# Limiting the number of row scatters in flight in the expert dispatch on the GpSimd queue

A Trainium2 kernel in raw Bass, reviewed for correctness before it was run.

## The reference

~~~python
import numpy as np
import jax
import jax.numpy as jnp
def _softmax(x, axis=-1):
    return jax.nn.softmax(x, axis=axis)
def _gelu(x):
    return jax.nn.gelu(x, approximate=True)
def _silu(x):
    return jax.nn.silu(x)
def _sigmoid(x):
    return jax.nn.sigmoid(x)
def _layernorm(x, axis=-1, eps=1e-05):
    m = jnp.mean(x, axis=axis, keepdims=True)
    v = jnp.var(x, axis=axis, keepdims=True)
    return (x - m) / jnp.sqrt(v + eps)
def _scatter_add(tgt, idx, src, axis=0):
    return tgt.at[idx].add(src)
def _segment_sum(src, seg, n):
    return jax.ops.segment_sum(src, seg, n)
kernel_name = 'mk_perceiver_d1_seqx_r4_dbbf55'
def setup_inputs(seed: int=0):
    np.random.seed(seed)
    _w = jnp.asarray
    def _rec_inputs():
        import jax
        import jax.numpy as jnp
        _rk = jax.random.key(seed)
        x = 7.22e-05 + 1 * jax.random.normal(jax.random.fold_in(_rk, 1), (32, 64, 256), jnp.float32)
        _lenS = 64 - jax.random.randint(jax.random.fold_in(_rk, 7), (32,), 0, max(1, 64 // 4) + 1, jnp.int32)
        _lenS2 = 1601 - jax.random.randint(jax.random.fold_in(_rk, 8), (32,), 0, max(1, 1601 // 4) + 1, jnp.int32)
        _ctx_1024P = jax.random.normal(jax.random.fold_in(_rk, 11), (32, 16, 256), jnp.float32)
        _ctx_1024c = jax.random.dirichlet(jax.random.fold_in(_rk, 511), 0.3 * jnp.ones((16,), jnp.float32), (32, 1601))
        _ctx_1024t = jnp.einsum('bsk,bkd->bsd', _ctx_1024c, _ctx_1024P)
        _ctx_1024t = _ctx_1024t * jax.lax.rsqrt(jnp.mean(jnp.square(_ctx_1024t)) + 1e-12) * 0.953939
        ctx_1024 = 4.13588e-05 + 0.999923 * (_ctx_1024t + 0.3 * jax.random.normal(jax.random.fold_in(_rk, 611), (32, 1601, 256), jnp.float32))
        return (x, ctx_1024)
    x, ctx_1024 = _rec_inputs()
    def _L0_xattn_setup():
        import jax, jax.numpy as jnp
        import numpy as np
        LN_EPS = 1e-05
        key = jax.random.key(seed)
        ks = jax.random.split(key, 12)
        B, S, D = (4, 512, 256)
        s = 1.0 / np.sqrt(D)
        return {'query': jax.random.normal(ks[0], (B, S, D), jnp.float32), 'key_in': jax.random.normal(ks[1], (B, S, D), jnp.float32), 'value': jax.random.normal(ks[2], (B, S, D), jnp.float32), 'Wq': jax.random.normal(ks[3], (D, D), jnp.float32) * s, 'bq': jax.random.normal(ks[4], (D,), jnp.float32) * s, 'Wk': jax.random.normal(ks[5], (D, D), jnp.float32) * s, 'bk': jax.random.normal(ks[6], (D,), jnp.float32) * s, 'Wv': jax.random.normal(ks[7], (D, D), jnp.float32) * s, 'bv': jax.random.normal(ks[8], (D,), jnp.float32) * s, 'gamma': jnp.ones((D,), jnp.float32), 'beta': jnp.zeros((D,), jnp.float32)}
    _L0_xattn_all = _L0_xattn_setup()
    _L0_xattn_in = {k: v for k, v in _L0_xattn_all.items() if k in ('Wq', 'bq', 'Wk', 'bk', 'Wv', 'bv', 'gamma', 'beta')}
    del _L0_xattn_all
    def _L0_attn_setup():
        import jax, jax.numpy as jnp
        import numpy as np
        D = 256
        H = 16
        S = 2
        MAX_LEN = 512
        HEAD_DIM = D // H // S
        DV = D // H
        SCALING = (D // H) ** (-0.5)
        key = jax.random.key(seed)
        k1, k2, k3, k4, k5, k6 = jax.random.split(key, 6)
        L, B = (2046, 4)
        input_tensor = jax.random.normal(k1, (L, B, D), dtype=jnp.float32)
        w_kv = jax.random.normal(k2, (MAX_LEN // S, MAX_LEN), dtype=jnp.float32) / np.sqrt(MAX_LEN)
        w_q = jax.random.normal(k3, (D // S, D), dtype=jnp.float32) / np.sqrt(D)
        b_q = jax.random.normal(k4, (D // S,), dtype=jnp.float32) * 0.01
        w_out = jax.random.normal(k5, (D, D), dtype=jnp.float32) / np.sqrt(D)
        b_out = jax.random.normal(k6, (D,), dtype=jnp.float32) * 0.01
        return {'input_tensor': input_tensor, 'w_kv': w_kv, 'w_q': w_q, 'b_q': b_q, 'w_out': w_out, 'b_out': b_out}
    _L0_attn_all = _L0_attn_setup()
    _L0_attn_in = {k: v for k, v in _L0_attn_all.items() if k in ('w_kv', 'w_q', 'b_q', 'w_out', 'b_out')}
    del _L0_attn_all
    def _L0_ffn_setup():
        import jax, jax.numpy as jnp
        import numpy as np
        DIM = 256
        EXPERT_DIM = 128
        N_EXPERTS = 16
        TOPK = 2
        SHARED_HIDDEN = EXPERT_DIM * TOPK
        B, T = (4, 256)
        def _moe_forward(x, router_w, router_bias, up_proj, gate_proj, down_proj, sh_gate, sh_up, sh_down):
            Bb, Tt, D = x.shape
            flat = x.reshape(Bb * Tt, D)
            N = flat.shape[0]
            logits = flat @ router_w.T
            topk_scores, topk_idx = jax.lax.top_k(logits + router_bias, TOPK)
            topk_scores = jax.nn.softmax(topk_scores, axis=-1)
            combine = jnp.zeros((N, N_EXPERTS), flat.dtype)
            combine = combine.at[jnp.arange(N)[:, None], topk_idx].add(topk_scores)
            up_all = jnp.einsum('nd,kde->nke', flat, up_proj)
            gate_all = jnp.einsum('nd,kde->nke', flat, gate_proj)
            hidden = jax.nn.silu(gate_all) * up_all
            down_all = jnp.einsum('nke,ked->nkd', hidden, down_proj)
            out = jnp.einsum('nk,nkd->nd', combine, down_all)
            sh_hidden = jax.nn.silu(flat @ sh_gate.T) * (flat @ sh_up.T)
            out = out + sh_hidden @ sh_down.T
            return out.reshape(Bb, Tt, D)
        key = jax.random.key(seed)
        ks = jax.random.split(key, 9)
        std = 0.02
        return {'x': jax.random.normal(ks[0], (B, T, DIM), jnp.float32), 'router_w': jax.random.normal(ks[1], (N_EXPERTS, DIM), jnp.float32) * std, 'router_bias': jnp.zeros((N_EXPERTS,), jnp.float32), 'up_proj': jax.random.normal(ks[2], (N_EXPERTS, DIM, EXPERT_DIM), jnp.float32) * std, 'gate_proj': jax.random.normal(ks[3], (N_EXPERTS, DIM, EXPERT_DIM), jnp.float32) * std, 'down_proj': jax.random.normal(ks[4], (N_EXPERTS, EXPERT_DIM, DIM), jnp.float32) * std, 'sh_gate': jax.random.normal(ks[5], (SHARED_HIDDEN, DIM), jnp.float32) * std, 'sh_up': jax.random.normal(ks[6], (SHARED_HIDDEN, DIM), jnp.float32) * std, 'sh_down': jax.random.normal(ks[7], (DIM, SHARED_HIDDEN), jnp.float32) * std}
    _L0_ffn_all = _L0_ffn_setup()
    _L0_ffn_in = {k: v for k, v in _L0_ffn_all.items() if k in ('router_w', 'router_bias', 'up_proj', 'gate_proj', 'down_proj', 'sh_gate', 'sh_up', 'sh_down')}
    del _L0_ffn_all
    return {'x': x, 'ctx_1024': ctx_1024, 'L0_xattn_Wq': _L0_xattn_in['Wq'], 'L0_xattn_bq': _L0_xattn_in['bq'], 'L0_xattn_Wk': _L0_xattn_in['Wk'], 'L0_xattn_bk': _L0_xattn_in['bk'], 'L0_xattn_Wv': _L0_xattn_in['Wv'], 'L0_xattn_bv': _L0_xattn_in['bv'], 'L0_xattn_gamma': _L0_xattn_in['gamma'], 'L0_xattn_beta': _L0_xattn_in['beta'], 'L0_attn_w_kv': _L0_attn_in['w_kv'], 'L0_attn_w_q': _L0_attn_in['w_q'], 'L0_attn_b_q': _L0_attn_in['b_q'], 'L0_attn_w_out': _L0_attn_in['w_out'], 'L0_attn_b_out': _L0_attn_in['b_out'], 'L0_ffn_router_w': _L0_ffn_in['router_w'], 'L0_ffn_router_bias': _L0_ffn_in['router_bias'], 'L0_ffn_up_proj': _L0_ffn_in['up_proj'], 'L0_ffn_gate_proj': _L0_ffn_in['gate_proj'], 'L0_ffn_down_proj': _L0_ffn_in['down_proj'], 'L0_ffn_sh_gate': _L0_ffn_in['sh_gate'], 'L0_ffn_sh_up': _L0_ffn_in['sh_up'], 'L0_ffn_sh_down': _L0_ffn_in['sh_down']}
def reference(x, ctx_1024, L0_xattn_Wq, L0_xattn_bq, L0_xattn_Wk, L0_xattn_bk, L0_xattn_Wv, L0_xattn_bv, L0_xattn_gamma, L0_xattn_beta, L0_attn_w_kv, L0_attn_w_q, L0_attn_b_q, L0_attn_w_out, L0_attn_b_out, L0_ffn_router_w, L0_ffn_router_bias, L0_ffn_up_proj, L0_ffn_gate_proj, L0_ffn_down_proj, L0_ffn_sh_gate, L0_ffn_sh_up, L0_ffn_sh_down):
    import jax
    import jax.numpy as jnp
    def _L0_xattn_ref(query, key_in, value, Wq, bq, Wk, bk, Wv, bv, gamma, beta):
        import jax, jax.numpy as jnp
        import numpy as np
        LN_EPS = 1e-05
        q = jnp.einsum('bsd,df->bsf', query, Wq) + bq
        k = jnp.einsum('bsd,df->bsf', key_in, Wk) + bk
        v = jnp.einsum('bsd,df->bsf', value, Wv) + bv
        attn = jnp.einsum('bqd,bkd->bqk', q, k)
        probs = jax.nn.softmax(attn, axis=-1)
        result = jnp.einsum('bqk,bkd->bqd', probs, v)
        x = result + query
        mu = jnp.mean(x, axis=-1, keepdims=True)
        var = jnp.mean((x - mu) ** 2, axis=-1, keepdims=True)
        return (x - mu) * jax.lax.rsqrt(var + LN_EPS) * gamma + beta
    def _L0_attn_ref(input_tensor, w_kv, w_q, b_q, w_out, b_out):
        import jax, jax.numpy as jnp
        import numpy as np
        D = 256
        H = 16
        S = 2
        MAX_LEN = 512
        HEAD_DIM = D // H // S
        DV = D // H
        SCALING = (D // H) ** (-0.5)
        L, B, _ = input_tensor.shape
        P = L // S + 1
        X = jnp.transpose(input_tensor, (1, 0, 2))
        q = X @ w_q.T + b_q
        Wp = w_kv.T[:L, :P]
        v = jnp.einsum('bld,lp->bdp', X, Wp)
        k = jnp.einsum('blc,lp->bcp', q, Wp)
        q = q * SCALING
        qh = q.reshape(B, L, H, HEAD_DIM).transpose(0, 2, 1, 3)
        kh = k.reshape(B, HEAD_DIM, H, P).transpose(0, 2, 1, 3)
        vh = v.reshape(B, DV, H, P).transpose(0, 2, 3, 1)
        attn = jnp.einsum('bhld,bhdp->bhlp', qh, kh)
        attn = jax.nn.softmax(attn.astype(jnp.float32), axis=-1).astype(attn.dtype)
        out = jnp.einsum('bhlp,bhpd->bhld', attn, vh)
        out = out.transpose(0, 2, 3, 1).reshape(B, L, D)
        out = out @ w_out.T + b_out
        return jnp.transpose(out, (1, 0, 2))
    def _L0_ffn_ref(x, router_w, router_bias, up_proj, gate_proj, down_proj, sh_gate, sh_up, sh_down):
        import jax, jax.numpy as jnp
        import numpy as np
        DIM = 256
        EXPERT_DIM = 128
        N_EXPERTS = 16
        TOPK = 2
        SHARED_HIDDEN = EXPERT_DIM * TOPK
        B, T = (4, 256)
        def _moe_forward(x, router_w, router_bias, up_proj, gate_proj, down_proj, sh_gate, sh_up, sh_down):
            Bb, Tt, D = x.shape
            flat = x.reshape(Bb * Tt, D)
            N = flat.shape[0]
            logits = flat @ router_w.T
            topk_scores, topk_idx = jax.lax.top_k(logits + router_bias, TOPK)
            topk_scores = jax.nn.softmax(topk_scores, axis=-1)
            combine = jnp.zeros((N, N_EXPERTS), flat.dtype)
            combine = combine.at[jnp.arange(N)[:, None], topk_idx].add(topk_scores)
            up_all = jnp.einsum('nd,kde->nke', flat, up_proj)
            gate_all = jnp.einsum('nd,kde->nke', flat, gate_proj)
            hidden = jax.nn.silu(gate_all) * up_all
            down_all = jnp.einsum('nke,ked->nkd', hidden, down_proj)
            out = jnp.einsum('nk,nkd->nd', combine, down_all)
            sh_hidden = jax.nn.silu(flat @ sh_gate.T) * (flat @ sh_up.T)
            out = out + sh_hidden @ sh_down.T
            return out.reshape(Bb, Tt, D)
        return _moe_forward(x, router_w, router_bias, up_proj, gate_proj, down_proj, sh_gate, sh_up, sh_down)
    x = x + _L0_xattn_ref(_layernorm(x, axis=-1), ctx_1024, ctx_1024, L0_xattn_Wq, L0_xattn_bq, L0_xattn_Wk, L0_xattn_bk, L0_xattn_Wv, L0_xattn_bv, L0_xattn_gamma, L0_xattn_beta)
    x = x + _L0_attn_ref(_layernorm(x, axis=-1), L0_attn_w_kv, L0_attn_w_q, L0_attn_b_q, L0_attn_w_out, L0_attn_b_out)
    x = x + _L0_ffn_ref(_layernorm(x, axis=-1), L0_ffn_router_w, L0_ffn_router_bias, L0_ffn_up_proj, L0_ffn_gate_proj, L0_ffn_down_proj, L0_ffn_sh_gate, L0_ffn_sh_up, L0_ffn_sh_down)
    return x
_drawn_inputs = setup_inputs
def setup_inputs(seed=0):
    import zlib
    import numpy as np
    out = dict(_drawn_inputs(seed))
    spreads = {'L0_xattn_gamma': (1.0, 0.2),
     'L0_xattn_beta': (0.0, 0.1),
     'L0_ffn_router_bias': (0.0, 0.8)}
    factors = {'L0_xattn_bk': 8.0,
     'L0_attn_w_q': 7.409,
     'L0_attn_b_q': 8.0,
     'L0_attn_b_out': 8.0,
     'L0_ffn_router_w': 8.0,
     'L0_ffn_up_proj': 8.0,
     'L0_ffn_gate_proj': 8.0,
     'L0_ffn_down_proj': 8.0,
     'L0_ffn_sh_gate': 6.17,
     'L0_ffn_sh_up': 6.114,
     'L0_ffn_sh_down': 6.124}
    for name, (base, spread) in spreads.items():
        noise = np.random.default_rng([zlib.crc32(name.encode()), seed]).standard_normal(out[name].shape)
        drawn = base * np.exp(spread * noise) if base else spread * noise
        out[name] = jnp.asarray(drawn.astype(out[name].dtype))
    for name, factor in factors.items():
        out[name] = (out[name] * factor).astype(out[name].dtype)
    return out
~~~

## The kernel before

This version passed the check below.

Parts that the change does not touch are left out, as marked.

~~~python
from contextlib import ExitStack
import concourse.bass as bass
from concourse import mybir
def perceiver_layer(nc, t, out):
    fp32 = mybir.dt.float32
    i32 = mybir.dt.int32
    u32 = mybir.dt.uint32
    ALU = mybir.AluOpType
    ACT = mybir.ActivationFunctionType
    AX = mybir.AxisListType
    x_in, ctx_in = t["x"], t["ctx_1024"]
    NL, NB, D = x_in.shape
    KEYS = ctx_in.shape[1]
    P = 128
    DH = D // P
    TOK = NL * NB
    PAIRS = TOK // P
    KT = KEYS // P
    TAIL = KEYS - KT * P
    Q = 32
    QUADS = P // Q
    BLOCKS = D // Q
    SLAB = (KT + 1) * Q
    KW = [KT * Q + max(0, min(Q, TAIL - Q * a)) for a in range(QUADS)]
    EXPS = [(a, lo, hi) for a in range(QUADS) for lo, hi in ((0, KW[a] // Q * Q), (KW[a] // Q * Q, KW[a])) if lo < hi]
    KG = 4
    EARLY = 5
    KPARTS = [range(lo, min(lo + KG, KT + 1)) for lo in range(0, KT + 1, KG)]
    LN_EPS = 1e-5
    RING = 3
    QD = t["L0_attn_w_q"].shape[0]
    HEADS = 16
    HD = QD // HEADS
    DV = D // HEADS
    NP = NL // 2 + 1
    Q_SCALE = float(DV) ** -0.5
    NG = TOK // P
    GB = P // NL
    CHUNKS = (4, 5, 5, 2)
    ROWS = 4
    KV_RING = 4
    HG = 6
    GROUPS = [(h, min(HG, HEADS - h)) for h in range(0, HEADS, HG)]
    NE, _, HID = t["L0_ffn_up_proj"].shape
    TOPK = 2
    NK = NG * TOPK
    SLOTS = (TOPK * TOK + NE * (P - 1)) // P
    NOWHERE = TOPK * TOK
    ROW = D + 1
    cross = ExitStack()
    with cross:
        def sb(name, shape, dt=fp32):
            return cross.enter_context(nc.sbuf_tensor(name, shape, dt))
        def sem(name):
            return cross.enter_context(nc.semaphore(name))
        banks = cross.enter_context(nc.psum_tensor("banks", [P, 8 * 512], fp32))
        bank = [banks[:, 512 * n:512 * n + 512] for n in range(8)]
        q_dram = nc.dram_tensor("q_by_pair", [PAIRS, Q, BLOCKS * P], fp32).ap()
        mid = nc.dram_tensor("mid", [TOK, 2 * D], fp32).ap()
        rows_dram = nc.dram_tensor("rows_by_expert", [SLOTS * P, ROW], fp32).ap()
        y_dram = nc.dram_tensor("expert_out", [TOPK * TOK, D], fp32).ap()
        ident = sb("ident", [P, P])
        ones = sb("ones", [P, P])
        ring_mem = sb("ring", [P, RING * 2 * (KT + 1) * D])
        ring = ring_mem[:, :].rearrange("p (r b k c) -> p r b k c", r=RING, b=2, c=D)
        ctxT_mem = sb("ctxT", [P, BLOCKS * 2 * SLAB])
        ctxT = ctxT_mem[:, :].rearrange("p (c b k) -> p c b k", c=BLOCKS, b=2)
        prob_mem = sb("prob", [P, 2 * (KT + 1) * P])
        prob = prob_mem[:, 0:(KT + 1) * P]
        probT = prob_mem[:, (KT + 1) * P:].rearrange("p (k q) -> p k q", q=P)
        x_all = sb("x_all", [P, PAIRS, D])
        xn_mem = sb("xn_all", [P, PAIRS * ROW])
        xn_all = xn_mem[:, 0:PAIRS * D].rearrange("p (i c) -> p i c", c=D)
        qT_mem = sb("qT_all", [P, DH * TOK])
        q_rep = qT_mem[:, 0:RING * BLOCKS * P].rearrange("p (r c s) -> p r c s", r=RING, c=BLOCKS)
        q_stage = [mem.rearrange("p (i d s) -> p i d s", i=4, d=DH)
                   for mem in (qT_mem[:, RING * BLOCKS * P:RING * BLOCKS * P + DH * 512], prob_mem[:, 0:DH * 512])]
        def views(mem, *shapes):
            at, got = 0, []
            for shape in shapes:
                size = 1
                for n in shape[1:]:
                    size *= n
                piece = mem[0:shape[0], at:at + size]
                if len(shape) > 2:
                    names = "abcd"[:len(shape) - 1]
                    piece = piece.rearrange(f"p ({' '.join(names)}) -> p {' '.join(names)}",
                                            **dict(zip(names[1:], shape[2:])))
                got.append(piece)
                at += size
            return got
        third = ring_mem[:, 2 * 2 * (KT + 1) * D:]
        wq, wk = views(third, [P, DH, D], [P, DH, D])
        wv = sb("wv", [P, DH, D])
        turned_mem = sb("turned", [P, 4 * DH * D])
        xnT, = views(turned_mem, [P, 2, DH, 512])
        w_outT, sh_gateT, sh_upT, sh_downT = views(turned_mem, [P, DH, D], [P, DH, D], [P, DH, D], [P, DH, D])
        w_mem = sb("w_mem", [P, 3 * DH * D])
        wqT, wkT, wqk = views(w_mem, [P, DH, D], [P, DH, D], [P, DH, D])
        bq_col = sb("bq_col", [P, DH])
        bk_col = sb("bk_col", [P, DH])
        bk_rep = sb("bk_rep", [P, DH, P])
        bqk_col = sb("bqk_col", [P, DH])
        bk_row = sb("bk_row", [P, D + 1])
        gamma_b = sb("gamma_b", [P, D])
        beta_b = sb("beta_b", [P, D])
        bv_b = sb("bv_b", [P, D])
        x_stats = sb("x_stats", [P, PAIRS, 6])
        x_mv = sb("x_mv", [P, PAIRS, 2])
        x_rstd = sb("x_rstd", [P, PAIRS])
        x_var = sb("x_var", [P, PAIRS])
        shift = sb("shift", [P, PAIRS])
        dotted = sb("dotted", [P, D])
        eps = sb("eps", [P, 1])
        seen = sb("seen", [P, 1])
        m_half = sb("m_half", [P, PAIRS])
        blockmax = sb("blockmax", [P, QUADS])
        rowmax = sb("rowmax", [P, 1])
        topped = sb("topped", [P, 1])
        negmax = sb("negmax", [P, 1])
        sums = sb("sums", [P, len(EXPS)])
        rowsum = sb("rowsum", [P, 1])
        rinv = sb("rinv", [P, 1])
        Un = sb("Un", [P, D])
        UT = sb("UT", [P, DH, P])
        res = sb("res", [P, D])
        scaled = sb("scaled", [P, D])
        stats = sb("stats", [P, 2, 6])
        mv = sb("mv", [P, 2, 2])
        var = sb("var", [P, 2])
        rstd = sb("rstd", [P, 2])
        stage = sb("stage", [P, 2, D])
        w_qT = sb("w_qT", [P, DH, QD])
        w_qp = sb("w_qp", [P, D])
        bout_b = sb("bout_b", [P, D])
        bq2_col = sb("bq2_col", [P, 1])
        w_pick = sb("w_pick", [P, GB, NP])
        w_rep = sb("w_rep", [P, HG, NP])
        k_mask = sb("k_mask", [P, HEADS])
        v_mask = sb("v_mask", [P, HEADS])
        (kv_in, x_nT, q_T, q_nat, k_T, k_blk, v_blk_0, attn, attnT, o_sb, oT, n2_now, v_blk_2) = views(
            ctxT_mem, [P, KV_RING, D], [P, DH, P], [P, 2, P], [P, P], [P, GB, NP], [P, GB, HEADS, NP],
            [P, GB, HEADS, DV], [P, HEADS, NP], [P, len(GROUPS), P], [P, D], [P, DH, P], [P, D], [P, GB, HEADS, DV])
        head_max = sb("head_max", [P, HEADS])
        head_sum = sb("head_sum", [P, HEADS])
        head_inv = sb("head_inv", [P, HEADS])
        x1_all = qT_mem[:, :].rearrange("p (g c) -> p g c", c=D)
        x2_all = x_all
        router_T = sb("router_T", [P, DH, NL])
        rbias_b = sb("rbias_b", [P, NE])
        not_below = sb("not_below", [P, P])
        lane = sb("lane", [P, NE])
        tile_no = sb("tile_no", [1, SLOTS + 1])
        blank = sb("blank", [P, ROW])
        w_gu, w_down, n2_first, n2T_low, passed = views(
            ring_mem, [P, NE, DH, 2 * HID], [P, NE, D], [P, NG, ROW], [P, TOK], [1, SLOTS + 1, NE])
        *raw_weights, w_q, router_w, w_kv4 = views(
            ring_mem[:, NE * DH * 2 * HID:], [P, DH, D], [P, DH, D], [P, DH, D], [P, DH, D], [P, D], [NE, D], [NP, P])
        n2T_high, v_blk_1 = views(prob_mem, [P, TOK], [P, GB, HEADS, DV])
        y_sb = views(prob_mem, [P, TOK], [P, ROWS, D])[1]
        n2T = [n2T_low, n2T_high]
        v_blk = [v_blk_0, v_blk_1, v_blk_2, views(w_mem, [P, GB, HEADS, DV])[0]]
        n2_second = xn_mem[:, :].rearrange("p (g c) -> p g c", c=ROW)
        n2 = [n2_first, n2_second]
        y_all = [qT_mem[:, :].rearrange("p (g c) -> p g c", c=D), xn_all]
        logits, chosen, counted, place, keep, logitsT, best, best_at = views(
            qT_mem, [P, NG, NE], [P, NE, NK], [P, NE, NK], [P, NE, NK], [P, NE, NK], [P, 512], [P, NG, 8], [P, NG, 8])
        (sh_silu, sh_hid, row_in, rowT, silu_g, hid, hidT) = views(
            ctxT_mem, [P, DH, 512], [P, 2, DH, 512], [P, ROWS, ROW], [P, 2, DH, P], [P, 2, HID], [P, 2, HID], [P, 2, P])
        best_at = best_at.bitcast(u32)
        best_f = sb("best_f", [P, NG, TOPK])
        gap_w = sb("gap_w", [P, NG])
        gap_e = sb("gap_e", [P, NG])
        gap_s = sb("gap_s", [P, NG])
        mix = sb("mix", [P, TOPK, NG])
        tiles_i = sb("tiles_i", [P, NE], i32)
        tiles_h = sb("tiles_h", [P, NE], i32)
        tiles_n = sb("tiles_n", [P, NE])
        tiles_to = sb("tiles_to", [P, NE])
        first_row = sb("first_row", [P, NE])
        place_f = sb("place_f", [P, NK])
        place_i = sb("place_i", [P, NK], u32)
        expert_f = sb("expert_f", [1, SLOTS + 1])
        expert_m = sb("expert_m", [1, SLOTS + 1])
        experts_i = sb("experts_i", [1, SLOTS + 1 + ROWS], i32)
        dest = sb("dest", [P, SLOTS], u32)
        S = bank[0:QUADS]
        T = bank[4:6]
        U = bank[6]
        M = bank[7]
        x_loaded = [sem(f"x_loaded{n}") for n in range(4)]
        qk_loaded = sem("qk_loaded")
        rest_loaded = sem("rest_loaded")
        ctx_loaded = [sem(f"ctx_loaded{r}") for r in range(RING)]
        stored = sem("stored")
        const_step = sem("const_step")
        wT_done = sem("wT_done")
        wT_copied = sem("wT_copied")
        bk_rep_ready = sem("bk_rep_ready")
        wqk_done = sem("wqk_done")
        wqk_copied = sem("wqk_copied")
        bk_row_copied = sem("bk_row_copied")
        x_stat_ready = sem("x_stat_ready")
        x_mv_ready = sem("x_mv_ready")
        x_var_ready = sem("x_var_ready")
        x_rstd_ready = sem("x_rstd_ready")
        xn_ready = sem("xn_ready")
        dot_ready = sem("dot_ready")
        xnT_done = sem("xnT_done")
        xnT_copied = sem("xnT_copied")
        qT_done = sem("qT_done")
        qT_copied = sem("qT_copied")
        xnb_ready = sem("xnb_ready")
        tails_ready = sem("tails_ready")
# ... lines 215 to 301 left out
        dest_ready = sem("dest_ready")
        scattered = sem("scattered")
        shared_up_done = sem("shared_up_done")
        shared_silu = sem("shared_silu")
# ... lines 306 to 325 left out
        PT_BANKS = (bank[0], bank[1], T[0], T[1])
        STAGED = (0, 1, 0, 0)
# ... lines 328 to 332 left out
        def _(sp):
# ... lines 334 to 421 left out
                                 t[f"L0_ffn_{of}_proj"][bass.ds(e, 1)].squeeze(0).rearrange("(k p) h -> p k h", p=P))\
                        .then_inc(experts_loaded, 16)
                sp.dma_start(w_down[:, bass.ds(e, 1), :].squeeze(1), t["L0_ffn_down_proj"][bass.ds(e, 1)].squeeze(0))\
                    .then_inc(experts_loaded, 16)
            BLANKED = SLOTS // (NG - KV_RING)
            def blank_tiles(s, n):
                sp.dma_start(rows_dram[bass.ds(s * P, n * P)].rearrange("(s p) c -> p s c", p=P),
                             blank[:, :].unsqueeze(1).broadcast_to([P, n, ROW])).then_inc(blanked, 16)
            for g in range(KV_RING):
                load_group(g, g)
            sp.wait_ge(prep_done, 5)
            for e in range(NE - (NG - KV_RING)):
                load_expert(e)
            sp.wait_ge(blank_ready, 2)
            with sp.Fori(1, NG // KV_RING) as it:
                for u in range(KV_RING):
                    g = it * KV_RING + u
                    sp.wait_ge(vrep_done, g - (KV_RING - 1))
                    load_group(g, u)
                    load_expert(g + (NE - NG))
                    blank_tiles((g - KV_RING) * BLANKED, BLANKED)
            blank_tiles((NG - KV_RING) * BLANKED, SLOTS - (NG - KV_RING) * BLANKED)
            def load_rows(s, r):
                sp.dma_start(row_in[:, r, :], rows_dram[bass.ds(s * P, P), :]).then_inc(row_loaded[r], 16)
            sp.wait_ge(scattered, 16 * NK)
            for s in range(ROWS):
                load_rows(s, s)
            with sp.Fori(1, SLOTS // ROWS) as it:
                for r in range(ROWS):
                    s = it * ROWS + r
                    sp.wait_ge(rowT_done, s - (ROWS - 1))
                    sp.wait_ge(dest_copied, s - (ROWS - 1))
                    load_rows(s, r)
            for s in range(SLOTS // ROWS * ROWS, SLOTS):
                sp.wait_ge(rowT_done, s - (ROWS - 1))
                sp.wait_ge(dest_copied, s - (ROWS - 1))
                load_rows(s, s % ROWS)
            for r in range(ROWS):
                sp.wait_ge(y_sent[r], 16 * ((SLOTS - r + ROWS - 1) // ROWS))
            for n, size in enumerate(CHUNKS):
                first = sum(CHUNKS[:n])
                for k in range(TOPK):
                    sp.dma_start(y_all[k][:, first:first + size, :],
                                 y_dram[k * TOK:(k + 1) * TOK, :].rearrange("(g p) c -> p g c", p=P)[:, first:first + size, :])\
                        .then_inc(y_loaded[n], 16)
            for n, size in enumerate(CHUNKS):
                first = sum(CHUNKS[:n])
                sp.wait_ge(mixed_ready, TOPK * (first + size))
                for q in range(GB):
                    sp.dma_start(out.rearrange("l (g q) c -> q l g c", q=GB)[q][:, first:first + size, :],
                                 x2_all[NL * q:NL * q + NL, first:first + size, :]).then_inc(written, 16)
            sp.wait_ge(written, 16 * len(CHUNKS) * GB)
        @block.gpsimd
        def _(pool):
            for r in range(RING):
                pool.memset(ring[:, r, :, KT, :], 0.0).then_inc(tails_ready, 1)
            pool.memset(ident[:, :], 0.0).then_inc(const_step, 1)
            pool.memset(m_half[:, :], -0.5).then_inc(const_step, 1)
            pool.memset(ones[:, :], 1.0).then_inc(const_step, 1)
            pool.memset(eps[:, :], LN_EPS).then_inc(const_step, 1)
            pool.wait_ge(const_step, 4)
            pool.affine_select(out=ident[:, :], in_=ident[:, :], compare_op=ALU.not_equal, fill=1.0, base=0,
                               pattern=[[-1, P]], channel_multiplier=1).then_inc(const_step, 1)
            pool.memset(blank[:, 0:D], 0.0).then_inc(blank_ready, 1)
            pool.iota(blank[:, D:ROW].bitcast(i32), pattern=[[0, 1]], base=NOWHERE, channel_multiplier=0)\
                .then_inc(blank_ready, 1)
            pool.memset(w_pick[:, :, :], 0.0).then_inc(zeroed, 1)
            pool.memset(k_mask[:, :], Q_SCALE).then_inc(zeroed, 1)
            pool.memset(v_mask[:, :], 1.0).then_inc(zeroed, 1)
            pool.memset(not_below[:, :], 0.0).then_inc(zeroed, 1)
            pool.memset(router_T[:, :, :], 0.0).then_inc(zeroed, 1)
            pool.wait_ge(zeroed, 5)
            pool.affine_select(out=k_mask[:, :], in_=k_mask[:, :], compare_op=ALU.is_ge, fill=0.0, base=0,
                               pattern=[[-HD, HEADS]], channel_multiplier=1).then_inc(masks_ready, 1)
            pool.affine_select(out=not_below[:, :], in_=not_below[:, :], compare_op=ALU.is_ge, fill=-1.0, base=-1,
                               pattern=[[1, P]], channel_multiplier=-1).then_inc(masks_ready, 1)
            for h, n in GROUPS:
                pool.affine_select(out=v_mask[:, h:h + n], in_=v_mask[:, h:h + n], compare_op=ALU.is_ge, fill=0.0, base=0,
                                   pattern=[[-NP, n]], channel_multiplier=1).then_inc(masks_ready, 1)
            pool.wait_ge(masks_ready, 5)
            pool.affine_select(out=k_mask[:, :], in_=k_mask[:, :], compare_op=ALU.is_ge, fill=0.0, base=HD - 1,
                               pattern=[[HD, HEADS]], channel_multiplier=-1).then_inc(masks_ready, 1)
            for h, n in GROUPS:
                pool.affine_select(out=v_mask[:, h:h + n], in_=v_mask[:, h:h + n], compare_op=ALU.is_ge, fill=0.0,
                                   base=NP - 1, pattern=[[NP, n]], channel_multiplier=-1).then_inc(masks_ready, 1)
            pool.iota(lane[:, :], pattern=[[1, NE]], base=0, channel_multiplier=0,
                      allow_small_or_imprecise_dtypes=True).then_inc(masks_ready, 1)
            pool.iota(tile_no[:, :], pattern=[[1, SLOTS + 1]], base=0, channel_multiplier=0,
                      allow_small_or_imprecise_dtypes=True).then_inc(masks_ready, 1)
            for n in range(4):
                part = slice(4 * n, 4 * n + 4)
                pool.wait_ge(x_mv_ready, 4 * n + 4)
                pool.tensor_scalar(x_var[:, part], x_mv[:, part, 1], LN_EPS, None, ALU.add).then_inc(x_var_ready, 1)
                pool.wait_ge(x_var_ready, n + 1)
                pool.tensor_tensor(x_rstd[:, part], x_var[:, part], m_half[:, part], ALU.pow).then_inc(x_rstd_ready, 1)
            def deviation(k, n):
                pool.wait_ge(mv_ready, 2 * k + (n + 1))
                pool.tensor_tensor(var[:, n:n + 1], mv[:, n, 1:2], eps[:, :], ALU.add).then_inc(var_ready, 1)
                pool.wait_ge(var_ready, 2 * k + (n + 1))
                pool.tensor_tensor(rstd[:, n:n + 1], var[:, n:n + 1], m_half[:, 0:1], ALU.pow).then_inc(rstd_ready, 1)
            def add_vectors(i):
                pool.wait_ge(dot_ready, i + 1)
                for to, vector in ((xn_all, bv_b), (x_all, beta_b)):
                    rows = to[:, bass.ds(i, 1), :].squeeze(1)
                    pool.tensor_tensor(rows, rows, vector[:, :], ALU.add).then_inc(xnb_ready, 1)
            pool.wait_ge(rest_loaded, 112)
            pool.wait_ge(xnT_done, 4)
            for i in range(2):
                add_vectors(i)
            with pool.Fori(2, PAIRS) as i:
                add_vectors(i)
                deviation(i - 2, 0)
                deviation(i - 2, 1)
            for k in range(PAIRS - 2, PAIRS):
                deviation(k, 0)
                deviation(k, 1)
            def keys_by_head(g):
                pool.wait_ge(k2_copied, g + 1)
                pool.tensor_tensor(k_blk, k_T.unsqueeze(2).broadcast_to([P, GB, HEADS, NP]),
                                   k_mask[:, :].unsqueeze(1).unsqueeze(3).broadcast_to([P, GB, HEADS, NP]),
                                   ALU.mult).then_inc(k_blk_ready, 1)
            def deviation2(k):
                pool.wait_ge(mv2_ready, k + 1)
                pool.tensor_tensor(var[:, 0:1], mv[:, 0, 1:2], eps[:, :], ALU.add).then_inc(var2_ready, 1)
                pool.wait_ge(var2_ready, k + 1)
                pool.tensor_tensor(rstd[:, 0:1], var[:, 0:1], m_half[:, 0:1], ALU.pow).then_inc(rstd2_ready, 1)
            def copy_rows(k):
                pool.wait_ge(n2_ready, k + 1)
                pool.tensor_copy(n2_second[:, bass.ds(k, 1), 0:D].squeeze(1), n2_now).then_inc(n2b_ready, 1)
            def with_bias(g):
                pool.wait_ge(xnT2_done, g + 1)
                pool.tensor_tensor(x1_all[:, bass.ds(g, 1), :].squeeze(1), x1_all[:, bass.ds(g, 1), :].squeeze(1),
                                   bout_b[:, :], ALU.add).then_inc(x1b_ready, 1)
            def turn(i, ahead=True, back4=True):
                if back4:
                    deviation2(i - 4)
                if ahead:
                    with_bias(i)
                if back4:
                    copy_rows(i - 4)
                if ahead:
                    keys_by_head(i)
            for k in range(TOPK):
                pool.iota(n2[k][:, :, D].bitcast(i32), pattern=[[P, NG]], base=k * TOK, channel_multiplier=1)\
                    .then_inc(dest_ready, 1)
            for i in range(4):
                turn(i, back4=False)
            with pool.Fori(4, NG) as i:
                turn(i)
            for i in range(NG, NG + 4):
                turn(i, ahead=False)
                if i == NG:
                    pool.wait_ge(x2_ready, NG - 3)
                    pool.memset(keep, 1.0).then_inc(dest_ready, 1)
                if i == NG + 1:
                    pool.wait_ge(dest_ready, TOPK + 1)
                    pool.memset(keep[:, :, 0:1], 0.0).then_inc(dest_ready, 1)
            pool.wait_ge(blanked, 16 * (NG - KV_RING + 1))
            pool.wait_ge(place_ready, 1)
            pool.wait_ge(n2a_ready, NG)
            pool.wait_ge(n2b_ready, NG)
            pool.wait_ge(dest_ready, TOPK)
            for g in range(NG):
                for k in range(TOPK):
                    c = g * TOPK + k
                    pool.indirect_dma_start(rows_dram, bass.IndirectOffsetOnAxis(ap=place_i[:, c:c + 1], axis=0),
                                            n2[k][:, g, :], None).then_inc(scattered, 16)
            def send(s, r):
                pool.wait_ge(y_ready, s + 1)
                pool.indirect_dma_start(y_dram, bass.IndirectOffsetOnAxis(ap=dest[:, s:s + 1], axis=0), y_sb[:, r, :], None,
                                        bounds_check=TOPK * TOK - 1, oob_is_err=False).then_inc(y_sent[r], 16)
            for n in range(SLOTS):
                send(n, n % ROWS)
        @block.scalar
        def _(act):
            act.dma_start(bq_col[:, :], t["L0_xattn_bq"].rearrange("(k p) -> p k", p=P),
                          allow_slow_non_contiguous=True).then_inc(qkb_loaded, 16)
            act.dma_start(bk_col[:, :], t["L0_xattn_bk"].rearrange("(k p) -> p k", p=P),
                          allow_slow_non_contiguous=True).then_inc(qkb_loaded, 16)
            act.wait_ge(wT_done, 1)
            act.copy(wqT.rearrange("p a b -> p (a b)"), bank[0][:, :]).then_inc(wT_copied, 1)
            act.wait_ge(wT_done, 2)
            act.copy(wkT.rearrange("p a b -> p (a b)"), bank[1][:, :]).then_inc(wT_copied, 1)
            act.wait_ge(wqk_done, 1)
            act.copy(wqk.rearrange("p a b -> p (a b)"), bank[2][:, :]).then_inc(wqk_copied, 1)
            def rows_turned(n):
                for dh in range(DH):
                    act.wait_ge(xnT_done, n + 1)
                    act.copy(xnT[:, n % 2, dh, :], T[dh][:, :]).then_inc(xnT_copied, 1)
            def query_blocks(n):
                m = STAGED[n]
                if n >= 2:
                    act.wait_ge(q_stored[m], 16 * QUADS * n)
                for dc in range(DH):
                    act.wait_ge(qT_done, 2 * n + dc + 1)
                    act.activation(q_stage[m][:, :, dc, :], bank[6 + dc][:, :].rearrange("p (i s) -> p i s", i=4),
                                   ACT.Identity, bias=bqk_col[:, dc:dc + 1]).then_inc(qT_copied, 1)
            def store_q(n, lo, hi):
                m = STAGED[n]
                act.wait_ge(qT_copied, 2 * n + 2)
                to = q_dram[4 * n:4 * n + 4].rearrange("i j (a x) -> j i a x", a=QUADS)
                for a in range(QUADS):
                    act.dma_start(to[:, lo:hi, a, :], q_stage[m][Q * a:Q * a + Q, lo:hi].rearrange("j i d s -> j i (d s)"))\
                        .then_inc(q_stored[m], 16)
            def load_q(r):
                for a in range(QUADS):
                    act.dma_start(q_rep[Q * a:Q * a + Q, r, :, :].rearrange("p c s -> p (c s)"), q_of(r)).then_inc(q_loaded[r], 16)
            rows_turned(0)
            act.wait_ge(wqk_done, 2)
            act.copy(bqk_col[:, :], bank[3][:, 300:300 + DH]).then_inc(wqk_copied, 1)
            act.wait_ge(wqk_copied, 2)
            query_blocks(0)
            store_q(0, 0, 1)
            rows_turned(1)
            act.wait_ge(wqk_done, 3)
            act.copy(bk_row[:, :], bank[3][:, 0:D + 1]).then_inc(bk_row_copied, 1)
            act.wait_ge(q_stored[0], 16 * QUADS)
            load_q(0)
            query_blocks(1)
            store_q(0, 1, 4)
            store_q(1, 0, 4)
            act.wait_ge(q_stored[0], 2 * 16 * QUADS)
            load_q(1)
            load_q(2)
            def turned_out(i):
                for g, ks in enumerate(KPARTS):
                    rows = P if ks[0] < KT else TAIL
                    act.wait_ge(probT_done, i * len(KPARTS) + (g + 1))
                    act.copy(probT[0:rows, ks[0]:ks[-1] + 1, :].rearrange("p a b -> p (a b)"),
                             PT_BANKS[g][0:rows, 0:len(ks) * P]).then_inc(probT_copied, 1)
            def exps(i):
                act.wait_ge(negmax_ready, i + 1)
                by_slab = prob.rearrange("p (k a j) -> p k a j", a=QUADS, j=Q)
                for n, (a, lo, hi) in enumerate(EXPS):
                    if hi - lo >= Q:
                        to = by_slab[:, lo // Q:hi // Q, a, :]
                        of = S[a][:, lo:hi].rearrange("p (k j) -> p k j", j=Q)
                    else:
                        to, of = by_slab[:, lo // Q, a, 0:hi - lo], S[a][:, lo:hi]
                    act.activation(to, of, ACT.Exp, bias=negmax[:, 0:1], accum_out=sums[:, n:n + 1]).then_inc(exp_done, 1)
            def UT_evac(i):
                act.wait_ge(UT_done, i + 1)
                act.copy(UT[:, :, :].rearrange("p a b -> p (a b)"), M[:, 0:D]).then_inc(UT_copied, 1)
            def turn(i, ahead=True, back1=True, back2=True):
                if back1:
                    turned_out(i - 1)
                if back2:
                    UT_evac(i - 2)
                if ahead:
                    exps(i)
            rows_turned(2)
            act.wait_ge(q_stored[1], 16 * QUADS)
            exps(0)
            query_blocks(2)
            turned_out(0)
            rows_turned(3)
            exps(1)
            query_blocks(3)
            with act.Fori(2, PAIRS) as i:
                turn(i)
            turn(PAIRS, ahead=False)
            turn(PAIRS + 1, ahead=False, back1=False)
            for m, to in enumerate((w_outT, sh_gateT, sh_upT, sh_downT)):
                act.wait_ge(prep_done, m + 2)
                act.copy(to.rearrange("p a b -> p (a b)"), bank[m][:, :]).then_inc(prep_copied, 1)
            def turn(i, p, ahead=True, back1=True, back2=True, back3=True, back4=True):
                if ahead:
                    act.wait_ge(xnT2_done, i + 1)
                    act.copy(x_nT.rearrange("p a b -> p (a b)"), bank[0][:, 0:D]).then_inc(xnT2_copied, 1)
                if back2:
                    act.wait_ge(attnT_done, i - 1)
                    act.copy(attnT[0:HG * NP].rearrange("p a b -> p (a b)"), bank[6][0:HG * NP, 0:len(GROUPS) * P])\
                        .then_inc(attnT_copied, 1)
                if back3:
                    act.wait_ge(oT_done, i - 2)
                    act.copy(oT.rearrange("p a b -> p (a b)"), bank[7][:, D:2 * D]).then_inc(oT_copied, 1)
                if ahead:
                    act.wait_ge(q2_done, i + 1)
                    act.activation(q_T[:, p, :], bank[0][:, D:D + P], ACT.Identity, bias=bq2_col[:, 0:1]).then_inc(q2_copied, 1)
                    act.wait_ge(qN_done, i + 1)
                    act.copy(q_nat.rearrange("p (h d) -> p h d", h=HEADS),
                             bank[0][:, D + P:D + P + QD].rearrange("p (d h) -> p h d", h=HEADS)).then_inc(qN_copied, 1)
                    if back1:
                        act.wait_ge(k_blk_ready, i)
                    act.wait_ge(k2_done, i + 1)
                    act.copy(k_T, bank[0][:, 0:GB * NP].rearrange("p (b n) -> p b n", b=GB)).then_inc(k2_copied, 1)
                if back4:
                    act.wait_ge(n2T_done, i - 3)
                    for dh in range(DH):
                        act.copy(n2T[dh][:, bass.ds((i - 4) * P, P)], bank[6][:, dh * P:dh * P + P]).then_inc(n2T_copied, 1)
                    act.copy(n2_first[:, bass.ds(i - 4, 1), 0:D].squeeze(1), n2_now).then_inc(n2a_ready, 1)
                if back1:
                    act.wait_ge(shifted_ready, i)
                    act.activation(attn, attn, ACT.Exp).then_inc(exp2_done, 1)
            act.wait_ge(rest_loaded, 112)
            for i in range(4):
                turn(i, i % 2, True, i >= 1, i >= 2, i >= 3, False)
            with act.Fori(2, NG // 2) as it:
                for p in range(2):
                    turn(it * 2 + p, p)
            for i in range(NG, NG + 4):
                turn(i, i % 2, False, i < NG + 1, i < NG + 2, i < NG + 3)
                if i >= NG + 2:
                    cols = slice(0, 3 * NL) if i == NG + 2 else slice(3 * NL, 4 * NL)
                    act.wait_ge(logitsT_done, i - NG - 1)
                    act.copy(logitsT[cols, :], bank[0][cols, :]).then_inc(logitsT_copied, 1)
            for q in range(4):
                for hc in range(DH):
                    act.wait_ge(shared_up_done, 2 * DH * q + hc + 1)
                    if q >= 1:
                        act.wait_ge(shared_hid_ready, DH * (q - 1) + hc + 1)
                    act.activation(sh_silu[:, hc, :], bank[1 + hc][:, :], ACT.Silu).then_inc(shared_silu, 1)
            act.wait_ge(gap_ready, 1)
            act.activation(gap_e[:, :], gap_w[:, :], ACT.Exp).then_inc(gap_exp, 1)
            def turn(s, p, ahead=True, back1=True):
                if ahead:
                    act.wait_ge(rowT_done, s + 1)
                    act.copy(rowT[:, p].rearrange("p a b -> p (a b)"), bank[p][:, 0:D]).then_inc(rowT_copied, 1)
                if back1:
                    act.wait_ge(gu_done, s)
                    act.activation(silu_g[:, 1 - p, :], bank[3 - p][:, 0:HID], ACT.Silu).then_inc(silu_done, 1)
            def hidden_out(k, p):
                act.wait_ge(hidT_done, k + 1)
                act.copy(hidT[:, p, :], bank[4 + p][:, 0:P]).then_inc(hidT_copied, 1)
            turn(0, 0, back1=False)
            turn(1, 1)
            with act.Fori(1, SLOTS // 2) as it:
                for p in range(2):
                    turn(it * 2 + p, p)
                    hidden_out(it * 2 + (p - 2), p)
            for s in range(SLOTS // 2 * 2, SLOTS + 2):
# ... lines 753 to 1465 left out
_INS = ["x", "ctx_1024", "L0_xattn_Wq", "L0_xattn_bq", "L0_xattn_Wk", "L0_xattn_bk", "L0_xattn_Wv", "L0_xattn_bv",
# ... lines 1467 to 1469 left out
def kernel(**inputs):
# ... lines 1471 to 1476 left out
    for name in _INS:
        a = _np.ascontiguousarray(inputs[name])
        arrays[f"in_{name}_dram"] = a
        tensors[name] = nc.dram_tensor(f"in_{name}_dram", a.shape, _mybir.dt.from_np(a.dtype), kind="ExternalInput").ap()
    shape = inputs["x"].shape
    out = nc.dram_tensor("out_dram", shape, _mybir.dt.from_np(_np.dtype("float32")), kind="ExternalOutput").ap()
# ... lines 1483 to 1486 left out
~~~

## The change

The change bounds how many indirect scatter DMAs the GpSimd queue has outstanding while it sends token rows to their expert slots in `rows_dram`. A new constant `AHEAD = 3` sets the window. Before scatter `c` is issued, the queue waits until the `scattered` semaphore shows that scatter `c - AHEAD` is complete. The 32 scatters and the final wait on all of them stay as they were.

~~~diff
--- before.py
+++ after.py
@@ -45,8 +45,9 @@
     TOPK = 2
     NK = NG * TOPK
     SLOTS = (TOPK * TOK + NE * (P - 1)) // P
     NOWHERE = TOPK * TOK
+    AHEAD = 3
     ROW = D + 1
     cross = ExitStack()
     with cross:
         def sb(name, shape, dt=fp32):
@@ -583,8 +584,10 @@
             pool.wait_ge(dest_ready, TOPK)
             for g in range(NG):
                 for k in range(TOPK):
                     c = g * TOPK + k
+                    if c >= AHEAD:
+                        pool.wait_ge(scattered, 16 * (c - AHEAD + 1))
                     pool.indirect_dma_start(rows_dram, bass.IndirectOffsetOnAxis(ap=place_i[:, c:c + 1], axis=0),
                                             n2[k][:, g, :], None).then_inc(scattered, 16)
             def send(s, r):
                 pool.wait_ge(y_ready, s + 1)
~~~

## The check

The check is the build for the chip, then a run in the instruction-level simulator with its race detector on. The run must end, and the outputs must be finite and agree with the reference within bounds. The ways it can end:

A. it passes
B. a data race: two accesses to the same memory (SBUF, PSUM or DRAM) that nothing orders, a PSUM bank conflict among them
C. a semaphore race: a wait that different increments can meet, or an increment or clear that is not ordered with a wait and can change what the wait sees
D. deadlock or hang: instructions wait on each other for ever, whether the build finds the cycle, the simulator stops, or the run times out
E. NaN or inf turns up in an output or on the way
F. wrong values: finite, but they differ from the reference by more than the check allows
G. a read of memory that was never written or still holds another tile's data, or an access out of bounds
H. the build refuses the kernel: no space, an operand or instruction that the hardware rules do not allow, or a check of the builder such as low-precision accumulation
I. the chip stops the program with an error

## The review, before the run

The change touches only the scatter loop on the GpSimd queue. With `TOK = 2048`, `NG = 16` and `TOPK = 2`, there are `NK = 32` scatters, each with `.then_inc(scattered, 16)`.

**Counts and progress.** The new wait first fires at `c = 3` with value 16, when scatters 0, 1 and 2 (48 in total) have been issued. At `c = 31` it asks for 464, when 496 has been issued. Every wait asks for 32 less than what is already issued, so it can always be met. GpSimd waits only on its own DMAs, whose inputs were settled by the waits above the loop. No deadlock cycle is visible.

**Data hazards on the rows.**
- `rows_dram` is blanked by SP, and `pool.wait_ge(blanked, 16 * (NG - KV_RING + 1))` asks for 208, which is all 13 blanking DMAs.
- `place_i` and both `n2` buffers are covered by `place_ready`, `n2a_ready`, `n2b_ready` and `dest_ready`.
- SP reads the rows after `sp.wait_ge(scattered, 16 * NK)`, which is 512, the full total.
- The change takes no edge away, and no buffer is reused because of the new wait.

**Shapes, space, numerics.** No operand, tile, dtype or index has changed. Nothing new can be unwritten, out of bounds or non-finite. The instruction form `wait_ge` is already used on this queue.

**The semaphore itself.** This is the place that deserves the least trust. All 32 scatters raise one semaphore, and the new wait reads it while several of them are in flight.
- At `c = 3`, `pool.wait_ge(scattered, 16)` runs with scatters 0, 1 and 2 outstanding and nothing ordering their completions. The 16 can come from scatter 0, from 1 or from 2.
- It can also be a mixture, because a DMA's 16 is made of single increments from engines that finish independently. For example, 6 + 5 + 5 meets the wait with no scatter complete.
- At `c = 4`, the wait for 32 runs with up to scatters 0, 1, 2 and 3 still pending. The same ambiguity returns on every trip to `c = 31`.

The Trainium skill's page "DMA: Bandwidth & Descriptors" says that DMAs through one queue are not ordered in completion. It also says that a count shared by two DMAs in flight can pass before the earlier one has landed, and asks for one semaphore per in-flight slot. Issuing all scatters from GpSimd is therefore no substitute for that.

The rest of the visible kernel follows this discipline. `ctx_loaded[r]`, `row_loaded[r]`, `y_sent[r]` and `y_loaded[n]` are split by slot or chunk. The waits shown on shared DMA semaphores (`blanked`, `q_stored[m]`, `rest_loaded`, `written`) ask for everything issued so far. The old use of `scattered` did the same, with one wait for 512. The new wait is the first visible one that asks for a partial total of concurrent DMAs.

No data depends on which scatter met the wait, so the values should stay right. A detector that checks semaphores would still object to a threshold that different unordered increments can reach. The change would pass only if completions on the GpSimd queue are treated as first in, first out. Waiting for the full count issued (`16 * c`) or using `AHEAD` semaphores in rotation would remove the ambiguity.

Chances: A 0.16, B 0.02, C 0.77, D 0.02, E 0.003, F 0.007, G 0.005, H 0.01, I 0.005.

Forecast: C

## The result

The version failed with a semaphore race.

~~~text
SemaphoreRace: Pool (I-958) waits for semaphore $220 scattered >= 16, which can be met by Pool (I-949) (incremented it to 16) and also by Pool (I-955) (incremented it to 48): on hardware the wait may pass after either.
~~~

## The repair

A later version passed the same check. Against the failing version:

~~~diff
--- before.py
+++ after.py
@@ -295,19 +295,19 @@
         before_done = sem("before_done")
         gap_ready = sem("gap_ready")
         gap_exp = sem("gap_exp")
         mix_ready = sem("mix_ready")
         tiles_step = sem("tiles_step")
         place_step = sem("place_step")
         place_ready = sem("place_ready")
         expert_step = sem("expert_step")
         dest_ready = sem("dest_ready")
-        scattered = sem("scattered")
+        scattered = [sem(f"scattered{r}") for r in range(AHEAD)]
         shared_up_done = sem("shared_up_done")
         shared_silu = sem("shared_silu")
         shared_hid_ready = sem("shared_hid_ready")
         shared_done = sem("shared_done")
         shared_added = sem("shared_added")
         rowT_done = sem("rowT_done")
         rowT_copied = sem("rowT_copied")
         dest_copied = sem("dest_copied")
         gu_done = sem("gu_done")
@@ -438,19 +438,20 @@
                 for u in range(KV_RING):
                     g = it * KV_RING + u
                     sp.wait_ge(vrep_done, g - (KV_RING - 1))
                     load_group(g, u)
                     load_expert(g + (NE - NG))
                     blank_tiles((g - KV_RING) * BLANKED, BLANKED)
             blank_tiles((NG - KV_RING) * BLANKED, SLOTS - (NG - KV_RING) * BLANKED)
             def load_rows(s, r):
                 sp.dma_start(row_in[:, r, :], rows_dram[bass.ds(s * P, P), :]).then_inc(row_loaded[r], 16)
-            sp.wait_ge(scattered, 16 * NK)
+            for r in range(AHEAD):
+                sp.wait_ge(scattered[r], 16 * ((NK - r + AHEAD - 1) // AHEAD))
             for s in range(ROWS):
                 load_rows(s, s)
             with sp.Fori(1, SLOTS // ROWS) as it:
                 for r in range(ROWS):
                     s = it * ROWS + r
                     sp.wait_ge(rowT_done, s - (ROWS - 1))
                     sp.wait_ge(dest_copied, s - (ROWS - 1))
                     load_rows(s, r)
             for s in range(SLOTS // ROWS * ROWS, SLOTS):
@@ -580,21 +581,21 @@
             pool.wait_ge(blanked, 16 * (NG - KV_RING + 1))
             pool.wait_ge(place_ready, 1)
             pool.wait_ge(n2a_ready, NG)
             pool.wait_ge(n2b_ready, NG)
             pool.wait_ge(dest_ready, TOPK)
             for g in range(NG):
                 for k in range(TOPK):
                     c = g * TOPK + k
                     if c >= AHEAD:
-                        pool.wait_ge(scattered, 16 * (c - AHEAD + 1))
+                        pool.wait_ge(scattered[c % AHEAD], 16 * (c // AHEAD))
                     pool.indirect_dma_start(rows_dram, bass.IndirectOffsetOnAxis(ap=place_i[:, c:c + 1], axis=0),
-                                            n2[k][:, g, :], None).then_inc(scattered, 16)
+                                            n2[k][:, g, :], None).then_inc(scattered[c % AHEAD], 16)
             def send(s, r):
                 pool.wait_ge(y_ready, s + 1)
                 pool.indirect_dma_start(y_dram, bass.IndirectOffsetOnAxis(ap=dest[:, s:s + 1], axis=0), y_sb[:, r, :], None,
                                         bounds_check=TOPK * TOK - 1, oob_is_err=False).then_inc(y_sent[r], 16)
             for n in range(SLOTS):
                 send(n, n % ROWS)
         @block.scalar
         def _(act):
             act.dma_start(bq_col[:, :], t["L0_xattn_bq"].rearrange("(k p) -> p k", p=P),
~~~

## Why

**The fault.** Two lines cause it together. The new wait `pool.wait_ge(scattered, 16 * (c - AHEAD + 1))` asks for part of a total. The line `.then_inc(scattered, 16)` lets every scatter in flight add to that same total.

With `AHEAD = 3`, the wait first runs at `c = 3`, where it asks for `16 * (3 - 3 + 1)`, which is 16. No other trip asks for 16, so I-958 in the message is the wait of `c = 3`. Before it, GpSimd has issued scatters 0, 1 and 2 and has waited for none of them. Their increments add up to 48.

The message fits these numbers. I-949 "incremented it to 16" and I-955 "incremented it to 48", so these are the first and the last of the three increments issued before the wait. Nothing in the code makes the three scatters complete in the order of issue. By the tool's account either one could be the increment that satisfies a threshold of 16, so the wait does not identify scatter 0. The wait of `c = 4`, for 32 of 64 issued, has the same shape, and so have the later ones to `c = 31`, which asks for 464 of 496. The tool reported only the first.

The version before the change read `scattered` once, in `sp.wait_ge(scattered, 16 * NK)`. That asks for 512, the sum of all 32 increments, which only the complete set can reach. This is why the earlier version passed with the same shared semaphore.

**The repair.** `scattered = [sem(f"scattered{r}") for r in range(AHEAD)]` makes three semaphores, and `.then_inc(scattered[c % AHEAD], 16)` deals the scatters out over them. The wait becomes `pool.wait_ge(scattered[c % AHEAD], 16 * (c // AHEAD))`.

- At `c = 3` it asks semaphore 0 for 16, and only scatter 0 has been issued on it.
- At `c = 6` it asks semaphore 0 for 32, and only scatters 0 and 3 have been issued on it.
- In general, `c // AHEAD` scatters precede `c` on its semaphore, so every wait asks for the full count issued there. At most one scatter per semaphore is in flight.

This is a cure and not a silencing. The wait now means that scatter `c - AHEAD` has completed, and the window of three holds.

The SP lines follow from the split. SP now waits for `16 * ((NK - r + AHEAD - 1) // AHEAD)` on each semaphore: 11, 11 and 10 scatters, which add up to 32. SP's read of `rows_dram` is thus ordered after all scatters, as before. These lines do not remove the reported race, but without them the split semaphores would leave SP's read without its order.

**What stays open.** The message shows whole steps of 16. It does not show whether the simulator also considers a mixture of partial increments from several scatters. Nothing shown says whether the window of three brings any benefit.

## On a chip

On a chip the wait could pass while scatter `c - AHEAD` is still in flight, since the Trainium skill's "DMA: Bandwidth & Descriptors" says that DMAs sharing a semaphore can fill each other's count; where the count is made up of parts of several scatters, more than three scatters could be outstanding. In the code shown no data hangs on this wait, and SP still waits for all 512 before it reads the rows, so the values should stay right (not run on a chip).

## The review in hindsight

The review named the cause and the letter. The deciding step was to set the first wait against what is outstanding at that point: "At `c = 3`, `pool.wait_ge(scattered, 16)` runs with scatters 0, 1 and 2 outstanding and nothing ordering their completions." That is the wait in the tool's message. The contrast with the old single wait for 512 explained why the same semaphore had been harmless before the change.

It also held apart two questions that are easily merged: whether any data depends on the wait, and whether the wait itself is well defined. It found the first safe and still forecast failure on the second.

One point is left unsaid in the proposed cures. The review offers "Waiting for the full count issued (`16 * c`)" beside rotating `AHEAD` semaphores. Both would remove the ambiguity, but the review does not say that they differ in the window they leave. Waiting for `16 * c` before scatter `c` leaves no earlier scatter in flight, so it would remove the ambiguity by reducing the window from three to one (not run). The repair took the rotation, which keeps the window.

## What to carry to other kernels

When a change adds a throttle on DMAs, compare each wait's value with the sum of all increments issued on that semaphore by then. If the value is smaller and several DMAs are in flight, the wait does not say which of them, if any, is done, even when one queue issued them all. Give each slot of the window its own semaphore and wait for everything issued on it. Then recount the consumers' waits per semaphore, as with 11, 11 and 10 here.
